# A change to a kernel

A Trainium2 kernel in raw Bass. Each change is traced through the code before it is run; then its result is given, and at the end why.

## The inputs

From the reference program:

~~~python
kernel_name = 'mk_cond_seq_d2_seqx_r4_2eda0f'
~~~

The reference program's inputs, by name, type and shape:

~~~text
x: float32 [128, 64, 256]
itok_B_0_2: int32 [128]
itok_B_0_15: int32 [128]
L0_cond_w1_nr: float32 [256, 256]
L0_cond_b1_nr: float32 [256]
L0_cond_w2_nr: float32 [256, 256]
L0_cond_b2_nr: float32 [256]
L0_cond_w1_tsr: float32 [256, 256]
L0_cond_b1_tsr: float32 [256]
L0_cond_w2_tsr: float32 [256, 256]
L0_cond_b2_tsr: float32 [256]
L0_cond_w1_sr: float32 [256, 512]
L0_cond_b1_sr: float32 [512]
L0_cond_w2_sr: float32 [512, 256]
L0_cond_b2_sr: float32 [256]
L0_cond_w3_sr: float32 [256, 256]
L0_cond_b3_sr: float32 [256]
L0_cond_gamma: float32 [256]
L0_cond_beta: float32 [256]
L1_cond_down_W: float32 [64, 256]
L1_cond_down_b: float32 [64]
L1_cond_up_W: float32 [256, 64]
L1_cond_up_b: float32 [256]
L1_cond_expert_W: float32 [16, 64, 64]
L1_cond_expert_b: float32 [16, 64]
L1_cond_domain_emb: float32 [16, 64]
L1_cond_ln_gamma: float32 [256]
L1_cond_ln_beta: float32 [256]
~~~

## The kernel

This version passes the check below. Parts that the changes do not touch are left out, as marked.

~~~python
from contextlib import ExitStack
import concourse.bass as bass
from concourse import mybir
F32 = mybir.dt.float32
F32R = mybir.dt.float32r
I32 = mybir.dt.int32
ALU = mybir.AluOpType
ACT = mybir.ActivationFunctionType
AX = mybir.AxisListType
P = 128
EPS = 1e-5
SR, NR, TSR, OTHER = range(4)
KINDS = 4
COL_B2_SR, COL_B1_NR, COL_B1_TSR, COL_B1_SR, COL_G1, COL_BETA1, COL_DOWN_B, COLS = 0, 2, 4, 6, 10, 12, 14, 15
def conditioned_layers(nc, x_feat, cond_dom, w1_sr, w2_sr, w1_two, last_w, last_b, per_feature, per_unit, out):
    B, _, KC, T = x_feat.shape
    H = KC * P
    A = per_unit.shape[0] - 1
    E = (per_unit.shape[1] - H) // (2 + 2 * A)
    TE = E + 2
    G = 4
    N = G * T
    TT = N // P
    S_MIN = B // G
    S_MAX = S_MIN + KINDS - 1
    POS = (S_MAX + 1) * G
    WIDTH = POS + 6 * G
    assert B == P and 2 * T == P and 2 * A == P and TT == 2 and KC == 2
    assert out.shape[0] == B + KINDS * (G - 1)
    with ExitStack() as ctx:
        def sb(name, shape, dt=F32):
            return ctx.enter_context(nc.sbuf_tensor(name, shape, dt))
        def ps(name, shape):
            return ctx.enter_context(nc.psum_tensor(name, shape, F32))
        def sem(name):
            return ctx.enter_context(nc.semaphore(name))
        W_DRAM = {"w1_sr": w1_sr, "w1_two": w1_two, "w2_sr": w2_sr, "last": last_w}
        W_COLS = {name: w.shape[1] for name, w in W_DRAM.items()}
        LW = KC * H
        W = {n: sb(n + "_sb", [P, c]) for n, c in W_COLS.items()}
        WH = {n: sb(n + "_hi", [P, c + LW * (n == "last")], F32R) for n, c in W_COLS.items()}
        WL = {n: sb(n + "_lo", [P, c + LW * (n == "last")], F32R) for n, c in W_COLS.items()}
        FEAT = sb("per_feature_sb", [P, COLS + KC * 2 * A + 2 * H])
        COL = FEAT[:, 0:COLS]
        DD = FEAT[:, COLS:COLS + KC * 2 * A].rearrange("p (c m) -> p c m", c=KC)
        G2 = FEAT[:, COLS + KC * 2 * A:].rearrange("p (v n) -> p v n", v=2)
        UNIT = sb("per_unit_sb", [A + 1, H + 2 * E + TE * 2 * A])
        UPB = UNIT[:, 0:H]
        EB = UNIT[0:A, H:H + E]
        EM = UNIT[0:A, H + E:H + 2 * E]
        EXP = UNIT[0:A, H + 2 * E:].rearrange("p (e m) -> p e m", e=TE)
        LB = sb("last_b_sb", [KINDS, H])
        LB_HI = sb("last_b_hi4", [KINDS, H], F32R)
        LB_LO = sb("last_b_lo4", [KINDS, H], F32R)
        LBH = sb("last_b_hi", [P, KINDS * H], F32R)
        IDI = sb("ids_i", [P, 2], I32)
        ident = sb("ident", [P, P])
        before = sb("before", [P, P])
        ones = sb("ones", [P, P])
        ones2 = sb("ones2", [P, P], F32R)
        seq_no = sb("seq_no", [P, 1])
        pos_no = sb("pos_no", [P, POS])
        sc = sb("sort_scratch", [P, 40])
        kind1 = sb("kind_onehot", [P, KINDS])
        start = sb("kind_start", [P, KINDS + 1])
        nslot_i = sb("kind_slots_i", [P, KINDS], I32)
        nslot_s = sb("kind_slots_s", [P, KINDS], I32)
        table_at = sb("table_at", [P, 1])
        kind_no = sb("kind_no", [P, 1])
        place = sb("place", [P, POS])
        below = sb("below", [P, POS])
        pad = sb("pad_scratch", [1, 4, POS])
        MOVES = sb("moves", [1, POS // G + 6, 2 * G], I32)
        IDS = sb("ids", [1, 2, WIDTH], I32)
        BND = sb("bounds", [1, KINDS], I32)
        BE = sb("expert_const", [A + 1, TE])
        CH = sb("const_hi", [TE, H], F32R)
        CL = sb("const_lo", [TE, H], F32R)
        T1 = sb("table_hi", [P, TE * H], F32R)
        T2 = sb("table_lo", [A + 2, TE * H], F32R)
        mhalf = sb("minus_half", [P, 2 * TT])
        XF = [sb(f"x{p}", [P, KC, G, T]) for p in range(2)]
        XH = [sb(f"x_hi{p}", [P, KC, G, T], F32R) for p in range(2)]
        XL = [sb(f"x_lo{p}", [P, KC, G, T], F32R) for p in range(2)]
        h1 = sb("h1", [P, 2 * KC, N])
        h1h = sb("h1_hi", [P, 2 * KC, N], F32R)
        h1l = sb("h1_lo", [P, 2 * KC, N], F32R)
        h2 = sb("h2", [P, KC, N])
        h2h = sb("h2_hi", [P, KC, N], F32R)
        h2l = sb("h2_lo", [P, KC, N], F32R)
        ZN = sb("zn", [P, TT, H])
        YT = [sb(f"yt{p}", [P, KC, N]) for p in range(2)]
        GF = [sb(f"gelu_f{p}", [P, N]) for p in range(2)]
        S = [sb(f"stack{p}", [P, TT, 3, T], F32R) for p in range(2)]
        X2 = [sb(f"stack_hi{p}", [A + 2, TT, 3, T], F32R) for p in range(2)]
        N2 = [sb(f"n{p}", [P, TT, H]) for p in range(2)]
        O = [sb(f"o{p}", [P, TT, H]) for p in range(2)]
        ST = [[sb(f"st{n}{p}", [P, TT, 6]) for p in range(2)] for n in range(2)]
        MV = [[sb(f"mv{n}{p}", [P, TT, 2]) for p in range(2)] for n in range(2)]
        VE = [sb(f"ve{p}", [P, 2, TT]) for p in range(2)]
        RS = [sb(f"rs{p}", [P, 2, TT]) for p in range(2)]
        NM = [sb(f"nm{p}", [P, TT]) for p in range(2)]
        H0 = ps("ps_h0", [P, 2, N])
        H1 = ps("ps_h1", [P, 2, N])
        ZP = [ps(f"ps_z{p}", [P, TT, H]) for p in range(2)]
        TP = ps("ps_t", [P, KC, N])
        DP = ps("ps_d", [P, 2 * N])
        UP = [ps(f"ps_u{p}", [P, TT, H]) for p in range(2)]
# ... lines 109 to 125 left out
        s_store_ids = sem("s_store_ids")
        s_lb_zero = sem("s_lb_zero")
        s_pad = sem("s_pad")
        s_const_ps = sem("s_const_ps")
        s_ct = sem("s_ct")
# ... lines 131 to 138 left out
        ld_x = [sem(f"ld_x{p}") for p in range(2)]
        st_out = [sem(f"st_out{p}") for p in range(2)]
        stored = sem("stored")
        x_hi = sem("x_hi")
        x_lo = sem("x_lo")
        x_used = sem("x_used")
# ... lines 145 to 149 left out
        h2_hi = sem("h2_hi")
        h0_full = sem("h0_full")
        h1_full = sem("h1_full")
        h2_full = sem("h2_full")
# ... lines 154 to 163 left out
        zn_act = sem("zn_act")
        t_ps = sem("t_ps")
        yt_act = sem("yt_act")
# ... lines 167 to 172 left out
        HEAD, MAIN, LATE, DRAIN = "head", "main", "late", "drain"
        HEAD_STEPS = 4
        TAIL_START = S_MIN - S_MIN % 2 - 2
        LAST_STEP = S_MAX + 4
        EARLY_PAIRS = 3
        PAIRS_IN_STEP = {-1: (3, 4), 0: (5, 6), 1: (7, 8)}
        assert TE == 2 * 9
        def steps(eng, n_slots, last_lag):
            for g in range(-1, HEAD_STEPS):
                yield g, g // 2, g % 2, HEAD
            with eng.Fori(HEAD_STEPS // 2, TAIL_START // 2) as i:
                for p in range(2):
                    yield 2 * i + p, i, p, MAIN
            with eng.Fori(TAIL_START // 2, (LAST_STEP + 1) // 2) as i:
                for p in range(2):
                    with eng.If(2 * i + p < n_slots):
                        yield 2 * i + p, i, p, LATE
                    with eng.Else():
                        with eng.If(2 * i + p < n_slots + last_lag):
                            yield 2 * i + p, i, p, DRAIN
        def pairs(where, g):
            return PAIRS_IN_STEP.get(g, ()) if where == HEAD else ()
        def table_bank(j):
            return DP[:, :].rearrange("p (e n) -> p e n", e=2) if j == 2 else UP[j % 2][:, :, :]
        def on_slot(eng, g, lag, where, n_slots):
            if (where == LATE and lag < 0) or (where == DRAIN and lag > 0):
                with eng.If(g < n_slots + lag):
                    yield g - lag
            elif where in (MAIN, LATE) or (where == HEAD and g >= lag):
                yield g - lag
        def bounds(eng):
            eng.wait_ge(s_load_ids, 1)
            _, v = nc.values_load_multi_w_load_instructions(
                BND[0:1, 0:KINDS], engines=[eng.engine], min_val=0, max_val=S_MAX,
                skip_runtime_bounds_check_because="sums of counts that add up to the number of sequences")
            return v
        def values(eng, ap, top):
            _, v = nc.values_load_multi_w_load_instructions(
                ap, engines=[eng.engine], min_val=0, max_val=top,
                skip_runtime_bounds_check_because="the entries are worked out from one-hot sums")
            return v
        flat_moves = MOVES[:, :, :].rearrange("a s m -> a (s m)")
        def kind_of(eng, slot):
            return values(eng, IDS[0:1, 1, bass.ds(slot * G, 1)], OTHER)[0]
        def pair_cols(tile):
            return tile[:, :, 0:3:2, :]
        def flat(ap):
            return ap.rearrange("p a n -> p (a n)")
        def load_sequence(eng, row, p, k):
            src = x_feat[bass.ds(row, 1), :, :, :].rearrange("a p c t -> (a p) c t")
            eng.dma_start(XF[p][:, :, k, :], src).then_inc(ld_x[p], 16)
        block = ctx.enter_context(nc.Block())
        @block.sync
        def _(sp):
            sp.dma_start(IDI[:, :], cond_dom).then_inc(s_ids_in, 16)
            for name in ("w1_sr", "w1_two"):
                sp.dma_start(W[name][:, :], W_DRAM[name]).then_inc(s_w_in[name], 16)
            def load(ids, p):
                for k in range(G):
                    load_sequence(sp, ids[k], p, k)
            def rows_to_load(slot):
                return values(sp, flat_moves[:, bass.ds(slot * 2 * G, G)], B - 1)
            def rows_to_store(slot):
                return values(sp, flat_moves[:, bass.ds((slot + 5) * 2 * G + G, G)], out.shape[0] - 1)
            sp.wait_ge(s_load_ids, 1)
            rows = values(sp, flat_moves[:, 0:G // 2], B - 1)
            for k in range(G // 2):
                load_sequence(sp, rows[k], 0, k)
            load(rows_to_load(1), 1)
            n_slots = bounds(sp)[OTHER]
            sp.wait_ge(s_lb, 1)
            sp.wait_ge(s_lbh_zero, 1)
            for row, half in enumerate((LB_HI, LB_LO)):
                sp.dma_start(LBH[row:row + 1, :].bitcast(F32), half[:, :].bitcast(F32)).then_inc(s_lb_low, 16)
            sp.wait_ge(s_ct, 1)
            sp.dma_start(T2[A:A + 1, :].bitcast(F32), CH[:, :].bitcast(F32)).then_inc(s_ct_in, 16)
            sp.dma_start(T2[A + 1:A + 2, :].bitcast(F32), CL[:, :].bitcast(F32)).then_inc(s_ct_in, 16)
            sp.wait_ge(s_store_ids, 1)
            for g, i, p, where in steps(sp, n_slots, 4):
                q = 1 - p
                if where == HEAD and g < 0:
                    continue
                if where == MAIN:
                    rows = values(sp, flat_moves[:, bass.ds((g + 2) * 2 * G, 2 * G)], out.shape[0] - 1)
                    to_load = [nc.s_assert_within(row, 0, B - 1, skip_runtime_bounds_check_because="an input's row")
                               for row in rows[0:G]]
                    to_store = rows[G:2 * G]
                for slot in on_slot(sp, g, -2, where, n_slots):
                    rows = to_load if where == MAIN else rows_to_load(slot)
                    sp.wait_ge(x_used, g + 1)
                    load(rows, p)
                for slot in on_slot(sp, g, 3, where, n_slots):
                    rows = to_store if where == MAIN else rows_to_store(slot)
                    sp.wait_ge(o_made, slot + 1)
                    for k in range(G):
                        sp.dma_start(out[bass.ds(rows[k], 1), :, :].rearrange("a t n -> (a t) n"),
                                     O[q][T * (k % 2):T * (k % 2) + T, k // 2, :]).then_inc(st_out[q], 16)
                if where in (LATE, DRAIN):
                    for slot in on_slot(sp, g, 4, where, n_slots):
                        sp.wait_ge(st_out[p], 16 * G * (i - 1))
                        sp.sem_inc(stored, 1)
        @block.gpsimd
        def _(pool):
            pool.memset(ones[:, :], 1.0)
            pool.memset(ident[:, :], 0.0).then_inc(s_const, 1)
            pool.iota(seq_no[:, :], pattern=[[0, 1]], base=0, channel_multiplier=1,
                      allow_small_or_imprecise_dtypes=True)
            pool.iota(pos_no[:, :], pattern=[[1, POS]], base=0, channel_multiplier=0,
                      allow_small_or_imprecise_dtypes=True).then_inc(s_const, 1)
            pool.wait_ge(s_const, 2)
            pool.affine_select(out=before[:, :], in_=ones[:, :], compare_op=ALU.is_gt, fill=0.0, base=0,
                               pattern=[[1, P]], channel_multiplier=-1)
            pool.affine_select(out=ident[:, :], in_=ident[:, :], compare_op=ALU.not_equal, fill=1.0, base=0,
                               pattern=[[-1, P]], channel_multiplier=1)
            pool.memset(mhalf[:, :], -0.5).then_inc(s_const, 1)
            for p in range(2):
                pool.memset(VE[p][:, :, :], 1.0).then_inc(s_ve_ones, 1)
            pool.wait_ge(s_placed, 2)
            for half in (WH["last"], WL["last"]):
                ins = pool.memset(half[:, OTHER * LW:].bitcast(F32), 0.0)
            ins.then_inc(s_zero_last, 1)
            pool.memset(LBH[:, :].bitcast(F32), 0.0).then_inc(s_lbh_zero, 1)
            b_sr, _, _, n_slots = bounds(pool)
            def low(dst, full, high, made, ready, g):
                pool.wait_ge(made, g + 1)
                pool.tensor_tensor(dst, full, high.bitcast(F32), ALU.subtract).then_inc(ready, 1)
            def power(g, p, where):
                for slot in on_slot(pool, g, 0, where, n_slots):
                    pool.wait_ge(var[0], slot + 1)
                for slot in on_slot(pool, g, 3, where, n_slots):
                    pool.wait_ge(var[1], slot + 1)
                    if where == DRAIN:
                        power_of_step(p)
                if where != DRAIN:
                    power_of_step(p)
            def power_of_step(p):
                pool.tensor_tensor(RS[p][:, :, :], VE[p][:, :, :], mhalf[:, :].rearrange("p (n t) -> p n t", n=2),
                                   ALU.pow).then_inc(rstd, 1)
            pool.wait_ge(s_ve_ones, 2)
            for g, i, p, where in steps(pool, n_slots, 3):
                q = 1 - p
                if where == HEAD and g < 0:
                    continue
                if where == DRAIN:
                    power(g, p, where)
                    continue
                with pool.If(g < b_sr):
                    for slot in on_slot(pool, g, 0, where, n_slots):
                        low(h1l[:, 0:2, :], h1[:, 0:2, :], h1h[:, 0:2, :], h0_full, h0_lo, g)
                        low(h1l[:, 2:4, :], h1[:, 2:4, :], h1h[:, 2:4, :], h1_full, h1_lo, g)
                        low(h2l[:, :, :], h2[:, :, :], h2h[:, :, :], h2_full, h2_lo, g)
                with pool.Else():
                    for slot in on_slot(pool, g, 0, where, n_slots):
                        low(h2l[:, 0, :], h2[:, 0, :], h2h[:, 0, :], h0_full, h0_lo, g)
                        low(h2l[:, 1, :], h2[:, 1, :], h2h[:, 1, :], h1_full, h1_lo, g)
                power(g, p, where)
        @block.vector
        def _(dve):
            done = [0]
            def step(ins):
                done[0] += 1
                ins.then_inc(s_prep, 1)
                dve.wait_ge(s_prep, done[0])
            C, D, LO, HI = sc[:, 0:1], sc[:, 1:2], sc[:, 2:3], sc[:, 3:4]
# ... lines 337 to 380 left out
            dve.tensor_copy(MOVES[:, 0:POS // G, 0:G],
                            ZP[0][0:1, 0, 0:POS].rearrange(by_slot, k=G)).then_inc(s_load_ids, 1)
            def weight_low(name):
                cut = slice(0, W_COLS[name])
                dve.wait_ge(s_wh[name], 1)
                dve.tensor_tensor(WL[name][:, cut], W[name][:, :], WH[name][:, cut].bitcast(F32),
                                  ALU.subtract).then_inc(s_wl[name], 1)
            weight_low("w1_sr")
            dve.wait_ge(s_ids_ps, 2)
            dve.tensor_copy(IDS[:, 1, 0:POS], ZP[1][0:1, 0, 0:POS])
            dve.tensor_scalar(pad[:, 0, :], H1[0:1, 1, 0:POS], -1.0, float(B), ALU.mult, ALU.add).then_inc(s_pad, 1)
            dve.tensor_copy(IDS[:, 0, 0:POS], H0[0:1, 1, 0:POS]).then_inc(s_ids, 1)
            dve.wait_ge(s_unit_in, 16)
            dve.tensor_tensor(BE[0:A, 0:E], EB, EM, ALU.add)
# ... lines 395 to 401 left out
            def table_low(j):
                bank = table_bank(j)
                at = slice(2 * H * j, 2 * H * (j + 1))
                dve.wait_ge(s_fold_hi, j + 1)
                dve.tensor_tensor(T2[0:A, at], flat(bank[0:A]), T1[0:A, at].bitcast(F32),
                                  ALU.subtract).then_inc(s_fold_lo, 1)
            n_slots = bounds(dve)[OTHER]
            def input_low(slot, p):
                dve.wait_ge(x_hi, slot + 1)
                dve.tensor_tensor(XL[p][:, :, :, :], XF[p][:, :, :, :], XH[p][:, :, :, :].bitcast(F32),
                                  ALU.subtract).then_inc(x_lo, 1)
            input_low(0, 0)
            weight_low("w2_sr")
            dve.wait_ge(s_pad, 1)
            step(dve.tensor_tensor(pad[:, 1, :], pad[:, 0, :], pos_no[0:1, :], ALU.add))
            step(dve.tensor_tensor(pad[:, 2, :], ZP[1][0:1, 1, 0:POS], pad[:, 1, :], ALU.mult))
            step(dve.tensor_tensor(pad[:, 3, :], pad[:, 1, :], pad[:, 2, :], ALU.subtract))
            dve.tensor_tensor(MOVES[:, 5:5 + POS // G, G:2 * G], ZP[0][0:1, 0, 0:POS].rearrange(by_slot, k=G),
                              pad[:, 3, :].rearrange(by_slot, k=G), ALU.add).then_inc(s_store_ids, 1)
            for j in range(EARLY_PAIRS):
                table_low(j)
            dve.wait_ge(s_lb_in, 16)
            step(dve.tensor_copy(LB_HI[:, :], LB[:, :]))
            dve.tensor_tensor(LB_LO[:, :], LB[:, :], LB_HI[:, :].bitcast(F32), ALU.subtract).then_inc(s_lb, 1)
            weight_low("last")
            dve.wait_ge(s_const_ps, 1)
            step(dve.tensor_copy(CH[:, :], TP[0:TE, 0, :]))
            dve.tensor_tensor(CL[:, :], TP[0:TE, 0, :], CH[:, :].bitcast(F32), ALU.subtract).then_inc(s_ct, 1)
            def first_moments(slot, p):
                dve.wait_ge(z_ps, slot + 1)
                for t in range(TT):
                    dve.bn_stats(ST[0][p][:, t, :], ZP[p][:, t, :]).then_inc(stat[0], 1)
                dve.wait_ge(stat[0], 2 * TT * slot + TT)
                dve.sem_inc(stats_seen, 1)
                for t in range(TT):
                    dve.bn_aggr(MV[0][p][:, t, :], ST[0][p][:, t, :]).then_inc(stat[0], 1)
                dve.wait_ge(stat[0], 2 * TT * slot + 2 * TT)
                dve.tensor_scalar(VE[p][:, 0, :], MV[0][p][:, :, 1], EPS, None, ALU.add).then_inc(var[0], 1)
            def minus_mean(slot, p):
                dve.wait_ge(rstd, slot + 1)
                dve.scalar_tensor_tensor(out=NM[p][:, :], in0=MV[0][p][:, :, 0], scalar=-1.0, in1=RS[p][:, 0, :],
                                         op0=ALU.mult, op1=ALU.mult).then_inc(nmr, 1)
            def second_stats(slot, p):
                dve.wait_ge(u_ps, slot + 1)
                for t in range(TT):
                    dve.bn_stats(ST[1][p][:, t, :], UP[p][:, t, :]).then_inc(stat[1], 1)
            def second_moments(slot, p, next_step):
                dve.wait_ge(stat[1], 2 * TT * slot + TT)
                dve.sem_inc(stats_seen, 1)
                for t in range(TT):
                    dve.bn_aggr(MV[1][p][:, t, :], ST[1][p][:, t, :]).then_inc(stat[1], 1)
                dve.wait_ge(stat[1], 2 * TT * slot + 2 * TT)
                dve.tensor_scalar(VE[next_step][:, 1, :], MV[1][p][:, :, 1], EPS, None, ALU.add).then_inc(var[1], 1)
                for t in range(TT):
                    ins = dve.scalar_tensor_tensor(out=N2[p][:, t, :], in0=UP[p][:, t, :],
                                                   scalar=MV[1][p][:, t, 0:1], in1=G2[:, 0, :],
                                                   op0=ALU.subtract, op1=ALU.mult)
                ins.then_inc(n2_made, 1)
            def finish(slot, g, i, p, where):
                q = 1 - p
                dve.wait_ge(rstd, g + 1)
                dve.wait_ge(n2_made, slot + 1)
                if where != HEAD or slot >= 2:
                    dve.wait_ge(st_out[q], 16 * G * (i - 2 if p == 0 else i - 1))
                for t in range(TT):
                    ins = dve.scalar_tensor_tensor(out=O[q][:, t, :], in0=N2[q][:, t, :],
                                                   scalar=RS[p][:, 1, t:t + 1], in1=G2[:, 1, :],
                                                   op0=ALU.mult, op1=ALU.add)
                ins.then_inc(o_made, 1)
            dve.wait_ge(s_ve_ones, 2)
            for g, i, p, where in steps(dve, n_slots, 3):
# ... lines 473 to 493 left out
                else:
                    for slot in on_slot(dve, g, -2, where, n_slots):
                        input_low(slot, p)
        @block.scalar
        def _(act):
            act.wait_ge(s_ids_in, 16)
            act.dma_start(UNIT[:, 0:per_unit.shape[1]], per_unit).then_inc(s_unit_in, 16)
            act.dma_start(W["w2_sr"][:, :], W_DRAM["w2_sr"]).then_inc(s_w_in["w2_sr"], 16)
            act.dma_start(FEAT[:, :], per_feature).then_inc(s_feat_in, 16)
            act.dma_start(W["last"][:, :], W_DRAM["last"]).then_inc(s_w_in["last"], 16)
            act.wait_ge(s_lb_zero, 1)
            act.dma_start(LB[0:OTHER, :], last_b).then_inc(s_lb_in, 16)
            def table_high(j):
                act.wait_ge(s_fold, j + 1)
                act.copy(T1[:, 2 * H * j:2 * H * (j + 1)], flat(table_bank(j))).then_inc(s_fold_hi, 1)
            def weight_high(name):
                act.wait_ge(s_w_in[name], 16)
                act.copy(WH[name][:, 0:W_COLS[name]], W[name][:, :]).then_inc(s_wh[name], 1)
            weight_high("w1_sr")
            act.wait_ge(s_load_ids, 1)
            rows = values(act, flat_moves[:, G // 2:G], B - 1)
            for k in range(G // 2):
                load_sequence(act, rows[k], 0, G // 2 + k)
            weight_high("w1_two")
            weight_high("w2_sr")
            for j in range(EARLY_PAIRS):
                table_high(j)
            act.wait_ge(s_feat_in, 16)
            b_sr, _, _, n_slots = bounds(act)
            act.wait_ge(s_ids, 1)
            act.wait_ge(s_stack, 2)
            def gelu(full, high, src, col, high_ready, full_ready):
                n = len(src)
                for dst, ready in ((high, high_ready), (full, full_ready)):
                    for m in range(n):
                        ins = act.activation(dst[:, m, :], src[m], ACT.Gelu, bias=COL[:, bass.ds(col + m, 1)])
                    ins.then_inc(ready, 1)
            def normalise(slot, p):
                act.wait_ge(nmr, slot + 1)
                for t in range(TT):
                    ins = act.activation(ZN[:, t, :], ZP[p][:, t, :], ACT.Identity, bias=NM[p][:, t:t + 1],
                                         scale=RS[p][:, 0, t:t + 1])
                ins.then_inc(zn_act, 1)
            def input_high(slot, i, p):
                act.wait_ge(ld_x[p], 16 * G * (i + 1))
                act.copy(XH[p][:, :, :, :], XF[p][:, :, :, :]).then_inc(x_hi, 1)
            input_high(0, 0, 0)
            for g, i, p, where in steps(act, n_slots, 1):
                q = 1 - p
                for slot in on_slot(act, g, 0, where, n_slots):
                    with act.If(g < b_sr):
                        act.wait_ge(h2_ps, g + 1)
                        gelu(h2[:, :, :], h2h[:, :, :], [ZP[p][:, 0, :], ZP[p][:, 1, :]], COL_B2_SR, h2_hi, h2_full)
                if not (where == HEAD and g < 0):
                    for j in pairs(where, g):
                        table_high(j)
                for slot in on_slot(act, g, 1, where, n_slots):
                    act.wait_ge(t_ps, slot + 1)
                    for c in range(KC):
                        ins = act.activation(YT[q][:, c, :], TP[:, c, :], ACT.Identity,
                                             bias=COL[:, COL_BETA1 + c:COL_BETA1 + c + 1],
                                             scale=COL[:, COL_G1 + c:COL_G1 + c + 1])
                    ins.then_inc(yt_act, 1)
                if where != DRAIN:
                    with act.If(g + 1 < b_sr):
                        act.wait_ge(h0_ps, g + 2)
                        gelu(h1[:, 0:2, :], h1h[:, 0:2, :], [H0[:, 0, :], H0[:, 1, :]], COL_B1_SR, h0_hi, h0_full)
                        act.wait_ge(h1_ps, g + 2)
                        gelu(h1[:, 2:4, :], h1h[:, 2:4, :], [H1[:, 0, :], H1[:, 1, :]], COL_B1_SR + 2, h1_hi, h1_full)
                    with act.Else():
                        for slot in on_slot(act, g, -1, where, n_slots):
                            col = 2 * kind_of(act, slot)
                            act.wait_ge(h0_ps, g + 2)
                            gelu(h2[:, 0:1, :], h2h[:, 0:1, :], [H0[:, 0, :]], col, h0_hi, h0_full)
                            act.wait_ge(h1_ps, g + 2)
                            gelu(h2[:, 1:2, :], h2h[:, 1:2, :], [H1[:, 0, :]], col + 1, h1_hi, h1_full)
                if where == HEAD and g < 0:
                    weight_high("last")
# ... lines 572 to 587 left out
        def _(pe):
            def table_pair(j):
                bank = table_bank(j)
                if j >= EARLY_PAIRS:
                    pe.wait_ge(s_fold_lo, j - 1)
                for e in range(2):
                    ins = pe.matmul(bank[:, e, :], EXP[:, 2 * j + e, :], UPB[0:A, :], start=True, stop=True)
                ins.then_inc(s_fold, 1)
# ... lines 596 to 599 left out
            pe.wait_ge(s_placed, 2)
            pe.matmul(ZP[0][0:1, 0, 0:POS], seq_no[:, :], place[:, :], start=True, stop=True).then_inc(s_ids_ps, 1)
            pe.matmul(ZP[1][0:1, 1, 0:POS], ones[:, 0:1], place[:, :], start=True, stop=True)
            pe.matmul(H0[0:1, 1, 0:POS], table_at[:, :], place[:, :], start=True, stop=True)
            pe.matmul(ZP[1][0:1, 0, 0:POS], kind_no[:, :], place[:, :], start=True, stop=True)
            pe.matmul(H1[0:1, 1, 0:POS], ones[:, 0:1], below[:, :], start=True, stop=True).then_inc(s_ids_ps, 1)
            pe.wait_ge(s_unit_in, 16)
            table_pair(0)
            pe.wait_ge(s_weights, 1)
            pe.matmul(TP[0:TE, 0, :], BE[:, :], UPB, start=True, stop=True).then_inc(s_const_ps, 1)
            table_pair(1)
            table_pair(2)
            pe.wait_ge(s_ids, 1)
            b_sr, b_nr, b_tsr, n_slots = bounds(pe)
            def products(out_ap, lhs, rhs, first, last):
                for n, (a, b) in enumerate(((0, 0), (0, 1), (1, 0))):
                    ins = pe.matmul(out_ap, lhs[a], rhs[b], start=first and n == 0, stop=last and n == 2)
                return ins
            def weight(name, row, width, c, m):
                at = slice((row + c) * width + m * P, (row + c) * width + (m + 1) * P)
                return WH[name][:, at], WL[name][:, at]
            def weights_ready(where, slot, *names):
                if where == HEAD and slot < 2:
                    for name in names:
                        pe.wait_ge(s_wl[name], 1)
            def first_layer(name, row, g, p, per_bank):
                for m in range(2 * per_bank):
                    bank, ready = ((H0, h0_ps), (H1, h1_ps))[m // per_bank]
                    for c in range(KC):
                        ins = products(bank[:, m % per_bank, :], weight(name, row, 2 * per_bank * P, c, m),
                                       (flat(XH[p][:, c, :, :]), flat(XL[p][:, c, :, :])), c == 0, c == KC - 1)
                    if m % per_bank == per_bank - 1:
                        ins.then_inc(ready, 1)
            def residual(bank, source):
                for t in range(TT):
                    for c in range(KC):
                        ins = pe.matmul(bank[:, t, c * P:(c + 1) * P], source(t, c), ident[:, :],
                                        start=(t == 0 and c == 0), stop=False,
                                        is_transpose=True)
                return ins
            def bank_free(slot):
                if not (isinstance(slot, int) and slot == 0):
                    pe.wait_ge(zn_act, slot)
            def input_tile(p):
                return lambda t, c: flat(XF[p][:, c, 2 * t:2 * t + 2, :])
            def last_layer(kind, highs, lows, p, first):
                residual(ZP[p], lambda t, c: flat(XF[p][:, c, 2 * t:2 * t + 2, :])).then_inc(x_used, 1)
                if first:
                    pe.wait_ge(s_lb_low, 32)
                pe.matmul(ZP[p][:, :, :], ones2[:, :],
                          LBH[:, bass.ds(kind * H, H)].unsqueeze(1).to_broadcast([P, TT, H]),
                          start=False, stop=False)
                def rows(half, c):
                    return half[:, bass.ds(kind * LW + c * H, H)]
                highs()
                for t in range(TT):
                    for c in range(KC):
                        for half in (WH["last"], WL["last"]):
                            pe.matmul(ZP[p][:, t, :], h2h[:, c, t * P:(t + 1) * P], rows(half, c),
                                      start=False, stop=False)
                lows()
                for t in range(TT):
                    for c in range(KC):
                        ins = pe.matmul(ZP[p][:, t, :], h2l[:, c, t * P:(t + 1) * P], rows(WH["last"], c),
                                        start=False, stop=(t == TT - 1 and c == KC - 1))
                ins.then_inc(z_ps, 1)
            def transposes(slot, where):
                if where == HEAD and slot == 0:
                    pe.wait_ge(s_ct, 1)
                pe.wait_ge(zn_act, slot + 1)
                for c in range(KC):
                    for t in range(TT):
                        ins = pe.transpose(TP[:, c, t * P:(t + 1) * P], ZN[:, t, c * P:(c + 1) * P], ident[:, :])
                ins.then_inc(t_ps, 1)
            def expert(slot, p, where):
                at = values(pe, IDS[0:1, 0, bass.ds(slot * G, G)], (TE - 1) * H)
                if where == HEAD and slot == 0:
                    pe.wait_ge(s_ct_in, 32)
                    pe.wait_ge(s_fold_lo, TE // 2)
                    pe.wait_ge(s_stack, 2)
                if where != HEAD or slot >= 2:
                    pe.wait_ge(n2_made, slot - 1)
                residual(UP[p], lambda t, c: YT[p][:, c, t * P:(t + 1) * P])
                pe.wait_ge(s_made, slot + 1)
                for t in range(TT):
                    for d in range(2):
                        for stack, table in ((S[p], T1), (X2[p], T2)):
                            ins = pe.matmul(UP[p][:, t, :], flat(stack[:, t, :, :])[:, d * T:d * T + P],
                                            table[:, bass.ds(at[2 * t + d], H)], start=False,
                                            stop=(table is T2 and t == TT - 1 and d == 1))
                ins.then_inc(u_ps, 1)
            def adapter(g, p, where):
                for slot in on_slot(pe, g, 1, where, n_slots):
                    transposes(slot, where)
                for slot in on_slot(pe, g, 2, where, n_slots):
                    expert(slot, p, where)
                for j in pairs(where, g):
                    table_pair(j)
            def start_layer_0(name, row, g, q, per_bank, where):
                for slot in on_slot(pe, g, -1, where, n_slots):
                    weights_ready(where, g + 1, name)
                    pe.wait_ge(x_lo, g + 2)
                    first_layer(name, row, g, q, per_bank)
            def finish_sr(g, p, where):
                weights_ready(where, g, "w2_sr")
                for half, (high, low) in enumerate(((h0_hi, h0_lo), (h1_hi, h1_lo))):
                    chunks = (2 * half, 2 * half + 1)
                    pe.wait_ge(high, g + 1)
                    for m in range(KC):
                        for c in chunks:
                            for n, w in enumerate(weight("w2_sr", 0, H, c, m)):
                                pe.matmul(ZP[p][:, m, :], w, h1h[:, c, :], start=(m == c == n == 0), stop=False)
                    pe.wait_ge(low, g + 1)
                    for m in range(KC):
                        for c in chunks:
                            ins = pe.matmul(ZP[p][:, m, :], weight("w2_sr", 0, H, c, m)[0], h1l[:, c, :],
                                            start=False, stop=(m == KC - 1 and c == 2 * KC - 1))
                ins.then_inc(h2_ps, 1)
                adapter(g, p, where)
                weights_ready(where, g, "last")
                pe.wait_ge(h2_full, g + 1)
                last_layer(SR, lambda: None, lambda: pe.wait_ge(h2_lo, g + 1), p,
                           where == HEAD and g == 0)
            def finish_other(g, p, where):
                for slot in on_slot(pe, g, 0, where, n_slots):
                    kind = kind_of(pe, slot)
                    weights_ready(where, g, "last")
                    last_layer(kind, lambda: pe.wait_ge(h1_hi, g + 1), lambda: pe.wait_ge(h1_lo, g + 1), p,
                               where == HEAD and g == 0)
                adapter(g, p, where)
            def by_next_kind(g, q, where, before):
                with pe.If(g + 1 < b_nr):
                    before()
                    start_layer_0("w1_two", 0, g, q, 1, where)
                with pe.Else():
                    before()
                    start_layer_0("w1_two", KC, g, q, 1, where)
            for g, i, p, where in steps(pe, n_slots, 2):
                q = 1 - p
                if where == HEAD and g == 0:
                    pe.wait_ge(s_zero_last, 1)
                    pe.wait_ge(s_store_ids, 1)
                if where == HEAD and g == 1:
                    for name in W:
                        pe.wait_ge(s_wl[name], 1)
                if where == HEAD and g < 0:
                    with pe.If(b_sr > 0):
                        start_layer_0("w1_sr", 0, g, q, 2, where)
                    with pe.Else():
                        by_next_kind(g, q, where, lambda: None)
                elif where == DRAIN:
                    adapter(g, p, where)
                else:
                    with pe.If(g >= b_sr):
                        by_next_kind(g, q, where, lambda: finish_other(g, p, where))
                    with pe.Else():
                        finish_sr(g, p, where)
                        with pe.If(g + 1 < b_sr):
                            start_layer_0("w1_sr", 0, g, q, 2, where)
                        with pe.Else():
                            by_next_kind(g, q, where, lambda: None)
                if where == HEAD and g < 0:
                    for j in pairs(where, g):
                        table_pair(j)
                for slot in on_slot(pe, g, 1, where, n_slots):
                    pe.wait_ge(yt_act, slot + 1)
                    for c in range(KC):
                        ins = pe.matmul(DP[:, 0:N], DD[:, c, :], YT[q][:, c, :],
                                        start=(c == 0), stop=(c == KC - 1))
                    ins.then_inc(d_ps, 1)
def kernel(**inputs):
    import numpy as np
    import concourse.bacc as bacc
    from concourse.bass_utils import run_bass_kernel_spmd as run
    v = {k: np.ascontiguousarray(a) for k, a in inputs.items()}
    x = v["x"]
    B, T, H = x.shape
    KC = H // P
    PADDING = 3 * KINDS
    def vector(name):
        return v[name].reshape(-1, P).T
    def weights(*names):
        return np.concatenate([v[n].reshape(-1, P, v[n].shape[1]).transpose(1, 0, 2).reshape(P, -1) for n in names],
                              axis=1)
    def every_row(a, rows=P):
        return np.broadcast_to(a.reshape(1, -1), (rows, a.size))
    up = v["L1_cond_up_W"].T
    A, E = v["L1_cond_down_W"].shape[0], v["L1_cond_expert_W"].shape[0]
    down = v["L1_cond_down_W"].T.reshape(KC, P, A).transpose(1, 0, 2)
    down_b = v["L1_cond_down_b"].reshape(A, 1)
    expert = v["L1_cond_expert_W"].transpose(1, 0, 2)
# ... lines 791 to 812 left out
    for name, a in data.items():
        a = np.ascontiguousarray(a)
        arrays[f"in_{name}"] = a
        args.append(nc.dram_tensor(f"in_{name}", a.shape, mybir.dt.from_np(a.dtype), kind="ExternalInput").ap())
    args.append(nc.dram_tensor("out_0", (B + PADDING, T, H), F32, kind="ExternalOutput").ap())
# ... lines 818 to 821 left out
~~~

## The check

Each version is built for the chip and then run in the instruction-level simulator with its race detector on. The run must end, and the outputs must be finite and agree with the reference within bounds. A version can fail by a data race, a semaphore race, a deadlock, NaN or inf, wrong values, a read of memory that it has not written, or a refusal by the build. The simulator fills memory that was never written with NaN and refuses most reads of bytes that still belong to an earlier tile.

## Change 1, to the kernel above

~~~diff
--- before.py
+++ after.py
@@ -70,7 +70,7 @@
         place = sb("place", [P, POS])
         below = sb("below", [P, POS])
         pad = sb("pad_scratch", [1, 4, POS])
-        MOVES = sb("moves", [1, POS // G + 6, 2 * G], I32)
+        MOVES = sb("moves", [1, POS // G + 8, 2 * G], I32)
         IDS = sb("ids", [1, 2, WIDTH], I32)
         BND = sb("bounds", [1, KINDS], I32)
         BE = sb("expert_const", [A + 1, TE])
@@ -233,7 +233,7 @@
             def rows_to_load(slot):
                 return values(sp, flat_moves[:, bass.ds(slot * 2 * G, G)], B - 1)
             def rows_to_store(slot):
-                return values(sp, flat_moves[:, bass.ds((slot + 5) * 2 * G + G, G)], out.shape[0] - 1)
+                return values(sp, flat_moves[:, bass.ds((slot + 7) * 2 * G + G, G)], out.shape[0] - 1)
             sp.wait_ge(s_load_ids, 1)
             rows = values(sp, flat_moves[:, 0:G // 2], B - 1)
             for k in range(G // 2):
@@ -248,28 +248,31 @@
             sp.dma_start(T2[A:A + 1, :].bitcast(F32), CH[:, :].bitcast(F32)).then_inc(s_ct_in, 16)
             sp.dma_start(T2[A + 1:A + 2, :].bitcast(F32), CL[:, :].bitcast(F32)).then_inc(s_ct_in, 16)
             sp.wait_ge(s_store_ids, 1)
-            for g, i, p, where in steps(sp, n_slots, 4):
+            rows_of_step = {}
+            for g, i, p, where in steps(sp, n_slots, 5):
                 q = 1 - p
-                if where == HEAD and g < 0:
-                    continue
                 if where == MAIN:
-                    rows = values(sp, flat_moves[:, bass.ds((g + 2) * 2 * G, 2 * G)], out.shape[0] - 1)
-                    to_load = [nc.s_assert_within(row, 0, B - 1, skip_runtime_bounds_check_because="an input's row")
-                               for row in rows[0:G]]
-                    to_store = rows[G:2 * G]
-                for slot in on_slot(sp, g, -2, where, n_slots):
-                    rows = to_load if where == MAIN else rows_to_load(slot)
-                    sp.wait_ge(x_used, g + 1)
-                    load(rows, p)
-                for slot in on_slot(sp, g, 3, where, n_slots):
+                    if p == 0:
+                        rows = values(sp, flat_moves[:, bass.ds((g + 3) * 2 * G, 4 * G)], out.shape[0] - 1)
+                        for step in range(2):
+                            at = step * 2 * G
+                            rows_of_step[step] = (
+                                [nc.s_assert_within(row, 0, B - 1, skip_runtime_bounds_check_because="an input's row")
+                                 for row in rows[at:at + G]], rows[at + G:at + 2 * G])
+                    to_load, to_store = rows_of_step[p]
+                for slot in on_slot(sp, g, 4, where, n_slots):
                     rows = to_store if where == MAIN else rows_to_store(slot)
                     sp.wait_ge(o_made, slot + 1)
                     for k in range(G):
                         sp.dma_start(out[bass.ds(rows[k], 1), :, :].rearrange("a t n -> (a t) n"),
-                                     O[q][T * (k % 2):T * (k % 2) + T, k // 2, :]).then_inc(st_out[q], 16)
+                                     O[p][T * (k % 2):T * (k % 2) + T, k // 2, :]).then_inc(st_out[p], 16)
+                for slot in on_slot(sp, g, -3, where, n_slots):
+                    rows = to_load if where == MAIN else rows_to_load(slot)
+                    sp.wait_ge(x_used, g + 2)
+                    load(rows, q)
                 if where in (LATE, DRAIN):
-                    for slot in on_slot(sp, g, 4, where, n_slots):
-                        sp.wait_ge(st_out[p], 16 * G * (i - 1))
+                    for slot in on_slot(sp, g, 5, where, n_slots):
+                        sp.wait_ge(st_out[q], 16 * G * (i - 2 if p == 0 else i - 1))
                         sp.sem_inc(stored, 1)
         @block.gpsimd
         def _(pool):
@@ -411,12 +414,15 @@
                 dve.tensor_tensor(XL[p][:, :, :, :], XF[p][:, :, :, :], XH[p][:, :, :, :].bitcast(F32),
                                   ALU.subtract).then_inc(x_lo, 1)
             input_low(0, 0)
+            dve.wait_ge(s_const_ps, 1)
+            step(dve.tensor_copy(CH[:, :], TP[0:TE, 0, :]))
+            dve.tensor_tensor(CL[:, :], TP[0:TE, 0, :], CH[:, :].bitcast(F32), ALU.subtract).then_inc(s_ct, 1)
             weight_low("w2_sr")
             dve.wait_ge(s_pad, 1)
             step(dve.tensor_tensor(pad[:, 1, :], pad[:, 0, :], pos_no[0:1, :], ALU.add))
             step(dve.tensor_tensor(pad[:, 2, :], ZP[1][0:1, 1, 0:POS], pad[:, 1, :], ALU.mult))
             step(dve.tensor_tensor(pad[:, 3, :], pad[:, 1, :], pad[:, 2, :], ALU.subtract))
-            dve.tensor_tensor(MOVES[:, 5:5 + POS // G, G:2 * G], ZP[0][0:1, 0, 0:POS].rearrange(by_slot, k=G),
+            dve.tensor_tensor(MOVES[:, 7:7 + POS // G, G:2 * G], ZP[0][0:1, 0, 0:POS].rearrange(by_slot, k=G),
                               pad[:, 3, :].rearrange(by_slot, k=G), ALU.add).then_inc(s_store_ids, 1)
             for j in range(EARLY_PAIRS):
                 table_low(j)
@@ -424,9 +430,6 @@
             step(dve.tensor_copy(LB_HI[:, :], LB[:, :]))
             dve.tensor_tensor(LB_LO[:, :], LB[:, :], LB_HI[:, :].bitcast(F32), ALU.subtract).then_inc(s_lb, 1)
             weight_low("last")
-            dve.wait_ge(s_const_ps, 1)
-            step(dve.tensor_copy(CH[:, :], TP[0:TE, 0, :]))
-            dve.tensor_tensor(CL[:, :], TP[0:TE, 0, :], CH[:, :].bitcast(F32), ALU.subtract).then_inc(s_ct, 1)
             def first_moments(slot, p):
                 dve.wait_ge(z_ps, slot + 1)
                 for t in range(TT):
@@ -516,10 +519,14 @@
                 load_sequence(act, rows[k], 0, G // 2 + k)
             weight_high("w1_two")
             weight_high("w2_sr")
+            b_sr, _, _, n_slots = bounds(act)
+            def input_high(slot, i, p):
+                act.wait_ge(ld_x[p], 16 * G * (i + 1))
+                act.copy(XH[p][:, :, :, :], XF[p][:, :, :, :]).then_inc(x_hi, 1)
+            input_high(0, 0, 0)
             for j in range(EARLY_PAIRS):
                 table_high(j)
             act.wait_ge(s_feat_in, 16)
-            b_sr, _, _, n_slots = bounds(act)
             act.wait_ge(s_ids, 1)
             act.wait_ge(s_stack, 2)
             def gelu(full, high, src, col, high_ready, full_ready):
@@ -534,16 +541,12 @@
                     ins = act.activation(ZN[:, t, :], ZP[p][:, t, :], ACT.Identity, bias=NM[p][:, t:t + 1],
                                          scale=RS[p][:, 0, t:t + 1])
                 ins.then_inc(zn_act, 1)
-            def input_high(slot, i, p):
-                act.wait_ge(ld_x[p], 16 * G * (i + 1))
-                act.copy(XH[p][:, :, :, :], XF[p][:, :, :, :]).then_inc(x_hi, 1)
-            input_high(0, 0, 0)
             for g, i, p, where in steps(act, n_slots, 1):
                 q = 1 - p
                 for slot in on_slot(act, g, 0, where, n_slots):
                     with act.If(g < b_sr):
                         act.wait_ge(h2_ps, g + 1)
-                        gelu(h2[:, :, :], h2h[:, :, :], [ZP[p][:, 0, :], ZP[p][:, 1, :]], COL_B2_SR, h2_hi, h2_full)
+                        gelu(h2[:, :, :], h2h[:, :, :], [TP[:, 0, :], TP[:, 1, :]], COL_B2_SR, h2_hi, h2_full)
                 if not (where == HEAD and g < 0):
                     for j in pairs(where, g):
                         table_high(j)
@@ -637,13 +640,17 @@
                                         start=(t == 0 and c == 0), stop=False,
                                         is_transpose=True)
                 return ins
-            def bank_free(slot):
-                if not (isinstance(slot, int) and slot == 0):
-                    pe.wait_ge(zn_act, slot)
             def input_tile(p):
                 return lambda t, c: flat(XF[p][:, c, 2 * t:2 * t + 2, :])
+            def input_residual(g, q, where):
+                for slot in on_slot(pe, g, -1, where, n_slots):
+                    if where == HEAD and g < 0:
+                        pe.wait_ge(x_lo, 1)
+                        pe.wait_ge(s_store_ids, 1)
+                    elif where != HEAD or g >= 1:
+                        pe.wait_ge(zn_act, g)
+                    residual(ZP[q], input_tile(q)).then_inc(x_used, 1)
             def last_layer(kind, highs, lows, p, first):
-                residual(ZP[p], lambda t, c: flat(XF[p][:, c, 2 * t:2 * t + 2, :])).then_inc(x_used, 1)
                 if first:
                     pe.wait_ge(s_lb_low, 32)
                 pe.matmul(ZP[p][:, :, :], ones2[:, :],
@@ -691,10 +698,20 @@
             def adapter(g, p, where):
                 for slot in on_slot(pe, g, 1, where, n_slots):
                     transposes(slot, where)
+                input_residual(g, 1 - p, where)
                 for slot in on_slot(pe, g, 2, where, n_slots):
                     expert(slot, p, where)
                 for j in pairs(where, g):
                     table_pair(j)
+            def adapter_of_sr(g, p, where):
+                input_residual(g, 1 - p, where)
+                for slot in on_slot(pe, g, 2, where, n_slots):
+                    expert(slot, p, where)
+                for j in pairs(where, g):
+                    table_pair(j)
+                pe.wait_ge(h2_full, g + 1)
+                for slot in on_slot(pe, g, 1, where, n_slots):
+                    transposes(slot, where)
             def start_layer_0(name, row, g, q, per_bank, where):
                 for slot in on_slot(pe, g, -1, where, n_slots):
                     weights_ready(where, g + 1, name)
@@ -702,22 +719,25 @@
                     first_layer(name, row, g, q, per_bank)
             def finish_sr(g, p, where):
                 weights_ready(where, g, "w2_sr")
+                if where == HEAD and g == 0:
+                    pe.wait_ge(s_ct, 1)
+                elif where != HEAD or g >= 2:
+                    pe.wait_ge(yt_act, g - 1)
                 for half, (high, low) in enumerate(((h0_hi, h0_lo), (h1_hi, h1_lo))):
                     chunks = (2 * half, 2 * half + 1)
                     pe.wait_ge(high, g + 1)
                     for m in range(KC):
                         for c in chunks:
                             for n, w in enumerate(weight("w2_sr", 0, H, c, m)):
-                                pe.matmul(ZP[p][:, m, :], w, h1h[:, c, :], start=(m == c == n == 0), stop=False)
+                                pe.matmul(TP[:, m, :], w, h1h[:, c, :], start=(m == c == n == 0), stop=False)
                     pe.wait_ge(low, g + 1)
                     for m in range(KC):
                         for c in chunks:
-                            ins = pe.matmul(ZP[p][:, m, :], weight("w2_sr", 0, H, c, m)[0], h1l[:, c, :],
+                            ins = pe.matmul(TP[:, m, :], weight("w2_sr", 0, H, c, m)[0], h1l[:, c, :],
                                             start=False, stop=(m == KC - 1 and c == 2 * KC - 1))
                 ins.then_inc(h2_ps, 1)
-                adapter(g, p, where)
+                adapter_of_sr(g, p, where)
                 weights_ready(where, g, "last")
-                pe.wait_ge(h2_full, g + 1)
                 last_layer(SR, lambda: None, lambda: pe.wait_ge(h2_lo, g + 1), p,
                            where == HEAD and g == 0)
             def finish_other(g, p, where):
@@ -738,7 +758,6 @@
                 q = 1 - p
                 if where == HEAD and g == 0:
                     pe.wait_ge(s_zero_last, 1)
-                    pe.wait_ge(s_store_ids, 1)
                 if where == HEAD and g == 1:
                     for name in W:
                         pe.wait_ge(s_wl[name], 1)
@@ -761,6 +780,7 @@
                 if where == HEAD and g < 0:
                     for j in pairs(where, g):
                         table_pair(j)
+                    input_residual(g, q, where)
                 for slot in on_slot(pe, g, 1, where, n_slots):
                     pe.wait_ge(yt_act, slot + 1)
                     for c in range(KC):
~~~

### Trace

1. Hunks in order.
 - MOVES grows from 42 to 44 rows (POS = 36·4 = 144); `rows_to_store` and the DVE write move from row offset 5 to 7.
 - The sync loop gets last_lag 5, runs g = -1, reads 16 MOVES entries per pair of steps, stores at lag 4 from `O[p]`, and loads at lag -3 into `XF[q]` behind `x_used >= g + 2`.
 - DVE: the CH/CL block moves ahead of `weight_low("w2_sr")`.
 - ACT: `bounds` and `input_high(0, 0, 0)` move ahead of the early tables; the SR second gelu reads TP.
 - PE: `bank_free` goes; `input_residual` is new and moves the residual of slot g+1 into step g; `adapter_of_sr` is new; `finish_sr` accumulates in TP; the `s_store_ids` wait moves.

2. MOVES indices. A MAIN step with p = 0 reads rows g+3 and g+4. The load half of row g+3+step is slot (g+step)+3. The store half is slot g+3+step-7 = (g+step)-4. Both match the lags. At g = 4 the store row is 7, which is slot 0. The DVE writes rows 7 to 42; the largest late row is 34+7 = 41, below 44. Indices agree.

3. Does the MAIN loop load a slot that may not exist? TAIL_START is 30, so g = 29 loads slot 32 unconditionally, and n_slots may be 32. Row 32 of the load half is inside the 36 written rows; an unfilled position sums to sequence 0, a legal row. XF[0] then takes an unused copy after `x_used >= 31`, which covers the residual of slot 30, its previous tenant. A wasteful load, not a wrong value.

4. Stores. At step g the store of slot g-4 waits `o_made >= g-3` and reads `O[p]`, of the same parity as g-4. `finish` for slot g-3 writes `O[q]` and waits 64·(i-2) for even g: odd slots 1 to 2i-5 number i-2. The stored count at lag 5 uses i-2 for even g (slots 1 to 2i-5) and i-1 for odd g (slots 0 to 2i-4). Last step: n_slots = 35 gives g = 39 for slot 34, and LAST_STEP is 39. Counts close.

5. TP as the SR accumulator. TP is 2·256 fp32 = 2 KiB, one bank. `start` is set only at m = c = n = 0, so its bits are cleared once and m = 1 overwrites first, as the Trainium skill's PSUM page allows. Before it, `yt_act >= g - 1` covers the YT read of slot g-2; at g = 0, `s_ct` covers the DVE reads of the constants. Transposes of slot g-1 follow `h2_full >= g + 1`, after both ACT gelu passes over TP. At g = 1 the gelu reads of slot 0 are covered by `h2_full >= 1` in step 0. TP ordering holds.

6. CH/CL moved earlier on DVE: `s_const_ps` comes from a PE matmul that waits `s_weights`, `s_placed` and `s_unit_in`. It stands before `table_pair(1)`, so no visible dependency on the later DVE work. The `s_weights` producer is in lines left out; the old wait had the same producer, only later on DVE. No cycle appears in the printed lines.

7. ZP as target of the early residual. Step g writes ZP[1-p] for slot g+1, whose last tenant is slot g-1. `zn_act >= g` means slot g-1 was normalised, and that followed `nmr`, hence its statistics. For g = -1 the wait on `s_store_ids` closes the DVE reads of both ZP banks in the prelude, and also serves g = 0. The PSUM side is ordered.

8. The source of that residual: who orders XF[q] for slot g+1? The old residual sat in `last_layer`, after `start_layer_0` of the same slot had executed `pe.wait_ge(x_lo, g + 2)`. The new one sits in step g, before that wait. `input_residual` contains `x_lo` only at g < 0:
 `if where == HEAD and g < 0: pe.wait_ge(x_lo, 1)` and `elif where != HEAD or g >= 1: pe.wait_ge(zn_act, g)`.
 At g = 0 neither branch runs, so `residual(ZP[1], input_tile(1))` reads XF[1] with no wait of its own.

9. Could an earlier PE wait imply that slot 1's four DMAs landed? They are issued by sync with `load(rows_to_load(1), 1)` and signal ld_x[1], 64 in all. Only `input_high` waits on ld_x in the printed code.
 - On PE by step 0, SR first: `x_lo >= 1` concerns slot 0. `s_fold_lo` values 2 and 3 come from the DVE prelude. `s_wl`, `s_ct`, `s_store_ids` and `s_zero_last` come from prelude work.
 - `h0_hi >= 1` and `h1_hi >= 1` come from the ACT gelu in ACT step -1. `h0_lo` and `h1_lo` come from Pool after `h0_full` and `h1_full`, from the same gelu.
 - ACT's `input_high` for slot 1 is not printed, but everything on ACT from its definition through that gelu and `weight_high("last")` is, and only `input_high(0, 0, 0)` appears. So slot 1's copy comes after the gelu increments, in the lines left out or later. The gelu signals say nothing about ld_x[1].
 `adapter_of_sr` then calls `input_residual` as its first statement. No edge from the DMA writes of XF[1] to the PE reads is found.

10. If b_sr = 0, `finish_other` adds `s_wl["last"]` and `s_lb_low >= 32`. The first follows ACT's `weight_high("last")`, still before slot 1's copy. The second counts other DMAs on the sync queue, and the Trainium skill's DMA page says completion there is not FIFO per issuing engine. The gap remains.

11. Consequence on the reuse side. This residual increments `x_used` to 2. Sync at g = 0 then loads slot 3 into XF[1]. That increment used to imply DVE's `input_low` of slot 1 had finished, through `x_lo`. Now PE may raise it before ACT and DVE have read XF[1] for XH and XL. A second unordered pair, write after read, follows from the same missing wait.

12. Later steps, g >= 1: `zn_act >= g` follows ACT's normalise of slot g-1. Whether `input_high` and `input_low` of slot g+1 precede that on ACT and DVE is decided by lines left out. This question stays open, but slot 1 does not depend on it.

13. Hang check. PE in step g waits `zn_act >= g`; it needs z_ps of slot g-1, given in step g-1, then DVE, Pool and ACT work for that slot. Sync's store at g needs slot g-4, finished a step earlier. At g = -1 sync waits `x_used >= 1`, given by PE after `x_lo >= 1` and `s_store_ids`, neither of which needs sync's loop. No cycle shown.

14. Weighing: indices, TP reuse, ZP reuse and store counts close. The PE read of XF[1] at step 0 lacks any order after the DMA of slot 1 on every schedule, and the slot 3 load into XF[1] lacks order after its ACT and DVE readers. In practice the DMA may land early, so values could look right, but the race detector should report the unordered accesses. NaN from an unlanded tile is the lesser possibility. The forecast is a data race on XF.

Verdict before the run: it fails with a data race (chance of passing: 12 in 100).

### Result

The version failed with a data race.

~~~text
RaceCondition: Single-core race (core 0)
READ(x1) without proper synchronization with prior op WRITE(x1) that updates ld_x1 to 16, but this READ only waited on ld_x1 >= 0. The prior op is SDMA packets on HWDGE queue of SP (qSPDynamicHW) engines 0,1,2,3,4,5,6,7,8,9,10,11,12,13,14,15 (#5 on engine 0).
Prior Instruction I-84 :  SP DMACopy out=[dt.float32@x1_set:[[512, 128], [256, 2], [1, 64]], R64[SP_bcreg0_lo:SP_bcreg0_hi]] in=[dt.float32@in_x_feat_set:R[SP_tmp_82][[64, 256], [1, 1], [1, 64]], R64[SP_bcreg0_lo:SP_bcreg0_hi]] queue=qSPDynamicHW mode=Copy oob_is_err=True cce_op=AluOpType.bypass single_packet=False ant_dge_precooked=False  update:S[ld_x1]+=16
Current Instruction I-2574 :  PE Matmult out=[dt.float32@ps_z1_set:[[512, 128], [1, 128]]] in=[dt.float32@ident_set:[[128, 128], [1, 128]], dt.float32@x1_set:[[512, 128], [1, 128]]] start_tensor_calc=True stop_tensor_calc=False is_transpose=True tile_size=(128, 128) tile_position=(0, 0) 
~~~

## Trying a fix

Steps 8, 9 and 11 found this fault: PE's I-2574 is the step-0 residual of slot 1 into `ps_z1`, reading `x1` with `ld_x1` >= 0, while SP's I-84 raises `ld_x1` to 16. `input_residual` must wait for its own slot's `x_lo` on every step.

~~~diff
--- before.py
+++ after.py
@@ -645,6 +645,6 @@
             def input_residual(g, q, where):
                 for slot in on_slot(pe, g, -1, where, n_slots):
+                    pe.wait_ge(x_lo, g + 2)
                     if where == HEAD and g < 0:
-                        pe.wait_ge(x_lo, 1)
                         pe.wait_ge(s_store_ids, 1)
                     elif where != HEAD or g >= 1:
~~~

`x_lo >= g + 2` follows the DVE read, the ACT read and the `ld_x` wait of slot g+1, so the residual is ordered after its load and `x_used` again frees `XF[q]`. The wait now precedes `transposes` and `expert`; a deadlock would need `input_high` or `input_low` of slot g+1 to depend on them. DVE issues that `input_low` in step g-1, so this is unlikely. A second hidden fault in left-out lines remains possible. Chance of passing: 84 in 100.

The patched version passed the check.

The run confirms that the wait closes the reported race and that no deadlock follows in the simulator; the patched version was not run on a chip. The patch cures the fault and gives up the early start of a residual before its own slot's `x_lo`; the wait also holds back the PE work that follows it in the step. The forecast's "The wait now precedes `transposes` and `expert`" is true of `adapter_of_sr` alone: in `adapter`, `transposes` comes before `input_residual`. In both, the `table_pair` calls also stand behind the wait, which the forecast's deadlock argument left out. The forecast's "DVE issues that `input_low` in step g-1" rests partly on left-out lines, since the printed call stands under an `else` whose condition is not shown.

## Why change 1 failed

The deciding rule is in the Trainium skill's DMA page: data has landed only once the full completion increment has arrived. In the passing kernel the residual sat in `last_layer`, after `start_layer_0` for the same slot had executed `pe.wait_ge(x_lo, g + 2)`. That wait also put `x_used` after ACT's and DVE's reads of the buffer.

On a chip the transpose could read stale bytes whenever the load is late; issue order and elapsed time guarantee nothing.

The trace in hindsight. Steps 8 and 9 decided it and hold.

Step 12's doubt for g >= 1 rested on left-out lines and is not settled by the failing run, which stopped at slot 1; the repaired wait covers every g. Step 6 rested partly on the unprinted producer of `s_weights`; the patched version keeps that move and passes. The write-after-read pair of step 11, which the failing run did not report, is absent from the patched version, since its wait precedes the `x_used` increment.

To carry over. When a read is hoisted into an earlier step, list the waits that its old place had already executed, here `x_lo` for the same slot, and check each branch of the new guard for them, or for a wait that implies them, above all the first trip that falls between the conditions.
